# A change to a kernel

A Trainium2 kernel in raw Bass. Each change is traced through the code before it is run; then its result is given, and at the end why.

## The inputs

From the reference program:

~~~python
kernel_name = 'mk_seq_postln_d1_jaxref_r8_c4c50a'
~~~

The reference program's inputs, by name, type and shape:

~~~text
L0_attn_x: float32 [2, 1024, 256]
L0_attn_w_aq: float32 [4, 4, 256, 128]
L0_attn_w_ak: float32 [4, 256, 128]
L0_attn_w_av: float32 [4, 256, 128]
L0_attn_w_ao: float32 [4, 4, 128, 256]
L0_ffn_gate_w: float32 [256, 64]
L0_ffn_bias: float32 [64]
L0_ffn_w_gate: float32 [64, 256, 96]
L0_ffn_w_up: float32 [64, 256, 96]
L0_ffn_w_down: float32 [64, 96, 256]
L0_ffn_ws_gate: float32 [256, 96]
L0_ffn_ws_up: float32 [256, 96]
L0_ffn_ws_down: float32 [96, 256]
~~~

## The kernel

This version passes the check below. Parts that the changes do not touch are left out, as marked.

~~~python
from contextlib import ExitStack
import numpy as np
import concourse.bass as bass
from concourse import mybir
ALU = mybir.AluOpType
ACT = mybir.ActivationFunctionType
AX_X = mybir.AxisListType.X
F32 = mybir.dt.float32
F32R = mybir.dt.float32r
BF16 = mybir.dt.bfloat16
U32 = mybir.dt.uint32
P = 128
B, T, M = 2, 1024, 256
G, H, D = 4, 4, 128
NT = T // P
TILES = B * NT
MC = M // P
HD = H * D
NEG = -1e30
EPS = 1e-5
E, K, F = 64, 6, 96
EG, KG = 8, 4
SCALE = 2.5
CAP = 2 * (256 * K // E)
PAIRS = E // 2
HOMES = 28
SLOT_CUTS = (0, 2, 8, 14, 20, 26, PAIRS)
SLOT_CHUNKS = len(SLOT_CUTS) - 1
CHUNK_AT = {n: g for g, n in enumerate(SLOT_CUTS[:-1])}
EB = 6
TURNS = 3
TABLES = 2 * TURNS
HALF = P // 2
TOKENS = B * T
TABLE = TOKENS + P
FINAL = 8
PER_ROW = TOKENS // P // FINAL
W_AT, T_AT, ROW = M, M + E, M + E + 4
FAR = 1.0e5
ABOVE, GONE = 1e30, -3e38
SLOTS = E * HALF
USED = HALF + CAP
BLANKS = 4
UNITS = TILES * G
HEADS = UNITS * H
PTB = 3
LAG = 2
RING = 3
XB = 4
QB = 3
VF = 2
VS = NT - VF
PRE_BANKS = 8
BLOCKS = ["K", 0, 1, 2, 3, "V"]
CHUNK = 4
CHUNKS = TILES // CHUNK
CW = CHUNK * P
HT = T // CW
SETS = 3
HIGH_AT = {("xt", 2): ["V"], ("projv", 1): ["K"], ("projv", 2): [0], ("proj", 0, "K", 1, 0): [1],
           ("proj", 0, 0, 0, 0): [2], ("proj", 0, 0, 1, 0): [3]}
LOW_AT = {("xt", 2): ["V"], ("projv", 1): ["K"], ("projv", 2): [0], ("proj", 0, "K", 1, 0): [1],
          ("proj", 0, 0, 1, 0): [2], ("proj", 0, 1, 1, 0): [3]}
MISC_AT = ("projv", CHUNK)
BLOCKS_IN_TURN = ["V", "K", 0, 1, 2, 3]
def blocks(u):
    return u // G % NT + 1
BETWEEN = [
# ... lines 69 to 104 left out
    seq = [("xt", i) for i in range(CHUNK)] + [("projv", i) for i in range(CHUNK)]
# ... lines 106 to 119 left out
            if name != "K" and c >= 1:
                seq.append(("projv", c * CHUNK + name))
    return seq
KSPLIT_AT = [14, 16, 18, 20]
K_LOAD_AT = [(8, 2), (9, 2), (10, 2), (11, 2)]
BLANK_AT = [(c, name, 0, 1) for c in range(CHUNKS) for name in (0, 2)]
def schedule():
    seq, waiting = [], []
    def product():
        u, j = waiting.pop(0)
        seq.append(("pv", u, j))
        if j == blocks(u) - 1:
            seq.append(("omul", u))
            if 0 <= u - NT * G + 1 < G:
                seq.append(("vsplit", u - NT * G + 1))
    def lagging(n):
        u, h = divmod(n, H)
        for j in range(-(-h * blocks(u) // H), -(-(h + 1) * blocks(u) // H)):
            seq.append(("ptrans", u, j))
            waiting.append((u, j))
            if len(waiting) > LAG:
                product()
            yield j
    def drain(below):
        while waiting and waiting[0][0] < below:
            product()
    def misc(i, at):
        out = []
        for step, ahead, heads in BETWEEN:
            tile = i + ahead
            if heads[min(i % NT, len(heads) - 1)] != at or not 0 <= tile < TILES:
                continue
            out.append((step[0], tile) + step[1:])
        return out
    late = H + 1
    for n in range(HEADS):
        u, h = divmod(n, H)
        i, g = divmod(u, G)
        seq.append(("score", u, h))
        if h == 0 and 1 <= u < UNITS - 1:
            seq.append(("qsplit", u + 1))
        before = n - late
        first = True
        if before >= 0:
            for _ in lagging(before):
                if first:
                    seq.append(("exp", u, h))
                first = False
        if first:
            seq.append(("exp", u, h))
        if (g, h) == (1, 2):
            drain(i * G)
        if h == 1 and u in KSPLIT_AT:
            seq.append(("ksplit", 1, KSPLIT_AT.index(u)))
        seq += misc(i, n % (G * H))
    p = TILES - 1
    seq += [("pick", p - 1, 6), ("pick", p - 1, 7), ("count", p - 1), ("fit", p - 1), ("place", p - 1)]
    seq += [("scat", p - 1, n) for n in range(3)]
    for m in range(HEADS - late, HEADS):
        for _ in lagging(m):
            pass
    drain(UNITS)
    seq += [(s, p) for s in ("outproj", "yadd", "norm", "x1t", "x1lo", "rtr", "sig")] + [("pick", p, n) for n in range(8)]
    seq += [("count", p), ("fit", p), ("place", p)] + [("scat", p, n) for n in range(3)]
    seq += [(s, p) for s in ("shared", "ht", "htlo", "sd", "zadd")]
    return seq
PRE_RINGED = ("xt", "tab", "proj", "projv")
RINGED = ("ptrans", "outproj", "x1t", "rtr", "ht", "count", "sd")
# ... lines 188 to 201 left out
def both_stages():
    first, then = projections(), schedule()
    at = first.index(LAST[0])
    assert first[at:] == LAST
    seq = first[:at]
    for h, between in enumerate(((), LAST[:3], LAST[3:], ())):
        seq += then[2 * h:2 * h + 2] + list(between)
    return seq + then[2 * H:]
LAST = [("proj", CHUNKS - 1, 3, 1, 0), ("proj", CHUNKS - 1, 3, 1, 1), ("rope", CHUNKS - 1, 3, 1), ("projv", TILES - 1)]
SEQ = both_stages()
PLACE = ring_places(SEQ)
PRE_TURNS = [sum(r == n for r, _ in PLACE.values()) for n in range(PRE_BANKS)]
PT_AT = {s[1:]: n for n, s in enumerate(s for s in SEQ if s[0] == "ptrans")}
PT_ALL = len(PT_AT)
PS_AT = {k: n for n, k in enumerate(k for k in PT_AT if k[1] >= VF)}
PROJ_AT = {s: n for n, s in enumerate(s for s in SEQ if s[0] in ("proj", "projv"))}
PROJ_ALL = len(PROJ_AT)
ROPE_AT = {s[1:]: n for n, s in enumerate(s for s in SEQ if s[0] == "rope")}
NAMES = len(BLOCKS) - 1
def chunk_of(step):
    return step[1] // CHUNK if step[0] == "projv" else step[1]
def ropes_until(c, name):
    return ROPE_AT[(c, name, 1)] + 1
def build(nc, x, w_aq, w_ak, w_av, w_ao, gate_w, bias, w_gate, w_up, w_down, ws_gate, ws_up, ws_down,
          rope_cos, rope_sin, out):
    slot_rows = nc.dram_tensor("slot_rows", (E * HALF, ROW), F32, kind="Internal").ap()
    inverses = nc.dram_tensor("inverses", (2, P * H), F32, kind="Internal").ap()
    qk_rows = nc.dram_tensor("qk_rows", (NAMES * HD, TOKENS), F32, kind="Internal").ap()
    v_rows = nc.dram_tensor("v_rows", (VS * P, G * D), F32, kind="Internal").ap()
    sums = nc.dram_tensor("sums", (TABLES * TABLE, M), F32, kind="Internal").ap()
    xf = x.rearrange("b t m -> (b t) m")
    of = out.rearrange("b t m -> (b t) m")
    with ExitStack() as ctx:
        def sb(name, shape, dt, where=ctx):
            return where.enter_context(nc.sbuf_tensor(name, shape, dt))
        def sem(name):
            return ctx.enter_context(nc.semaphore(name))
# ... lines 239 to 256 left out
        wsd_hi = sb("wsd_hi", [F, M], F32R)
        wsd_lo = sb("wsd_lo", [F, M], F32R)
        att = ExitStack()
        kt = [sb("kt0", [P, G, 2, T], F32R, att)]
        v_sb = [sb("v0", [P, G, VF, D], F32, att)]
        raw = ExitStack()
        w_raw = sb("w_raw", [P, 6, H * MC * D], F32, raw)
        prods = [sb("prods2", [P, 2, 2, CW], F32, raw)]
        raw.close()
        kt.append(sb("kt1", [P, G, 2, T], F32R, att))
        v = sb("v", [P, G, 2, VS, D], F32R, att)
        pre = ExitStack()
        w_two = sb("w_two", [P, 6, 2, HD * MC], F32R, pre)
        prods = [sb(f"prods{n}", [P, 2, 2, CW], F32, pre) for n in range(2)] + prods
        v_out = sb("v_out", [P, HD], F32, pre)
        tab_raw = sb("tab_raw", [P, 2, NT, D // 2], F32, pre)
        tab = sb("tab", [P, 2, T], F32, pre)
        xt_hi = sb("xt_hi", [P, 2, MC, CW], F32R, pre)
        xt_lo = sb("xt_lo", [P, 2, MC, CW], F32R, pre)
        pre.close()
        q_raw = sb("q_raw", [P, QB, HD], F32, att)
        qt_hi = sb("qt_hi", [P, 2, HD], F32R, att)
        qt_lo = sb("qt_lo", [P, 2, HD], F32R, att)
        probs = sb("probs", [P, 2, H, T], F32, att)
        whole = ExitStack()
        pt = sb("pt", [P, PTB, HD], F32, whole)
        whole.close()
        pt_hi = sb("pt_hi", [P, PTB, HD], F32R, att)
        pt_lo = sb("pt_lo", [P, PTB, HD], F32R, att)
        ot = sb("ot", [P, G, HD], F32, att)
        x1t_hi = sb("x1t_hi", [P, MC, P], F32R, att)
        x1t_lo = sb("x1t_lo", [P, MC, P], F32R, att)
        wo = sb("wo", [P, G * H, M], F32, att)
        inv_row = sb("inv_row", [P, 2, HD], F32, att)
        y_sb = sb("y_sb", [P, M], F32, att)
        z_sb = sb("z_sb", [P, M], F32, att)
        ht_hi = sb("ht_hi", [F, P], F32R, att)
# ... lines 294 to 306 left out
        top8 = sb("top8", [P, 8], F32, att)
        slot8 = sb("slot8", [P, 8], F32, att)
        slot_u = sb("slot_u", [P, 2, 8], U32, att)
        v_sb.append(sb("v1", [P, G, VF, D], F32, att))
        x_sb = sb("x_sb", [P, XB, M], F32, att)
        row = sb("row", [P, 2, ROW], F32, att)
        inv_sum = sb("inv_sum", [P, 2, 32], F32, att)
# ... lines 314 to 325 left out
        exp = ExitStack()
# ... lines 327 to 346 left out
        s_ps = ctx.enter_context(nc.psum_tensor("s_ps", [P, 2, T], F32))
        o_ps = ctx.enter_context(nc.psum_tensor("o_ps", [P, 512], F32))
        ring = ctx.enter_context(nc.psum_tensor("ring", [P, RING, 512], F32))
        const_ready = sem("const_ready")
        ident_ready = sem("ident_ready")
        pool_own = sem("pool_own")
        w_loaded = [sem(f"w_loaded{n}") for n in range(6)]
        wo_loaded = sem("wo_loaded")
        wr_loaded = sem("wr_loaded")
        wsd_loaded = sem("wsd_loaded")
        table_loaded = sem("table_loaded")
        bias_loaded = sem("bias_loaded")
# ... lines 359 to 372 left out
        proj_ready = sem("proj_ready")
        rot_ready = sem("rot_ready")
        tab_ready = sem("tab_ready")
        rope_stored = [sem(f"rope_stored{n}") for n in range(2 * SETS)]
        k_loaded = sem("k_loaded")
        k_hi_ready = sem("k_hi_ready")
        k_ready = sem("k_ready")
# ... lines 380 to 388 left out
        scores_ready = sem("scores_ready")
# ... lines 390 to 392 left out
        pv_done = sem("pv_done")
# ... lines 394 to 396 left out
        o_ready = sem("o_ready")
        attn_ready = sem("attn_ready")
# ... lines 399 to 413 left out
        dve_own = sem("dve_own")
# ... lines 415 to 428 left out
        frs_ready = sem("frs_ready")
        nmr_ready = sem("nmr_ready")
        fout_ready = sem("fout_ready")
        exp_own = sem("exp_own")
        fin_own = sem("fin_own")
        out_stored = sem("out_stored")
        block = ctx.enter_context(nc.Block())
        def score_cols(n):
            few = blocks(n // H) <= 4
            start = 512 * (n // 2 % 2) if few else 0
            return slice(start, start + blocks(n // H) * P)
        def scores_used(n):
            few = blocks(n // H) <= 4 and (n < 2 or blocks((n - 2) // H) <= 4)
            return n - 3 if few else n - 1
        GATE_UP = 2 * 2 * MC * F
        def gate_up_weights(n, e, c):
            return wexp[:, n % HOMES, 0:GATE_UP].rearrange("p (e a c f) -> p e a c f", e=2, a=2, c=MC)[:, e, :, c, :]
        def down_weights(n, e):
            return wexp[0:F, n % HOMES, GATE_UP + e * M:GATE_UP + (e + 1) * M]
        def bytes_of(*tiles):
            return sum(int(np.prod(z.shape[1:])) * 4 for z in tiles)
        def weights(tile, name):
            if name == "V":
                return tile.rearrange("p (h c d) -> p c h d", h=H, c=MC)
            return tile.rearrange("p (c z x) -> p c z x", c=MC, z=2)
        def by_halves(tile, name, raw):
            if name == "V":
                return tile
            if raw:
                return tile.rearrange("p (h y d) -> p y h d", h=H, d=D // 2)
            return tile.rearrange("p (y h d) -> p y h d", h=H, d=D // 2)
        kt_hi, kt_lo = [z[:, :, 0, :] for z in kt], [z[:, :, 1, :] for z in kt]
        raw_misc = v_sb[1][:, :, :, :].rearrange("p g n d -> p (g n d)")
        raw_r = raw_misc[:, 0:2 * M].rearrange("p (c n) -> p c n", c=MC)
        raw_d = raw_misc[0:F, 2 * M:3 * M]
        rows_of = qk_rows.rearrange("(n z x) t -> n z x t", n=NAMES, z=2)
        def load_k(eng, b, g):
            for z in range(2):
                eng.dma_start(kt_lo[b][z * D // 2:(z + 1) * D // 2, g, :].bitcast(F32),
                              rows_of[0, z, g * D // 2:(g + 1) * D // 2, b * T:(b + 1) * T]).then_inc(k_loaded, 16)
        def rope_done(eng, c, name):
            for n in range(2 * SETS):
                eng.wait_ge(rope_stored[n], 16 * len(range(n // 2, ropes_until(c, name), SETS)))
        PASSES = ((0, 0), (0, 1), (1, 0))
        PROJ_PASSES = [(xp, wp, c) for xp, wp in ((0, 0), (1, 0), (0, 1)) for c in range(MC)]
        def read(eng, step):
            r, turn = PLACE[step]
            eng.wait_ge(ring_read[r], turn + 1)
        def reader(ins, step):
            ins.then_inc(ring_read[PLACE[step][0]], 1)
        def bank(step):
            r = PLACE[step][0]
            if r < 4:
                return s_ps[:, r // 2, r % 2 * 512:r % 2 * 512 + 512]
            return o_ps[:, :] if r == 4 else ring[:, (r - 5) % RING, :]
        def wide(ap, n):
            return ap.rearrange("p (a x) -> p a x", a=1).to_broadcast([P, n, ap.shape[1]])
        def used(eng, semaphore, n):
            if n > 0:
                eng.wait_ge(semaphore, n)
        def x_bank(n):
            return s_ps[:, 0, n % 2 * 512:n % 2 * 512 + MC * P]
        def gate_bank(n):
            return s_ps[:, 1, n % 2 * 512:n % 2 * 512 + 2 * F]
        def hidden_bank(n):
            return (o_ps[0:F, 0:P], ring[0:F, 2, 0:P])[n % 2]
        def down_bank(n):
            return ring[:, n % 2, 0:M]
        def sum_rows(c):
            if c % 2 == 1:
                return fsum[:, c, 0, :]
            return (ring[:, 0, :], ring[:, 1, :], ring[:, 2, :], o_ps[:, :])[c // 2]
# ... lines 501 to 505 left out
        def _(sp):
            def load_x(n):
                i = n % TILES
                sp.dma_start(x_sb[:, n % XB, :], xf[i * P:(i + 1) * P, :]).then_inc(x_loaded[n % XB], 16)
# ... lines 510 to 532 left out
            def load_v(g):
                sp.dma_start(v[:, g, 1, :, :].bitcast(F32),
                             v_rows[:, g * D:(g + 1) * D].rearrange("(n p) d -> p n d", p=P)
                             ).then_inc(v_loaded[g % 2], 16)
            def load_pair(n):
                k = n % HOMES
                for a, w in enumerate((w_gate, w_up)):
                    dst = wexp[:, k, 0:GATE_UP].rearrange("p (e a y) -> p e a y", e=2, a=2)[:, :, a, :]
                    sp.dma_start(dst, w[2 * n:2 * n + 2, :, :].rearrange("e (p c) f -> p e (c f)", c=MC)
                                 ).then_inc(experts_loaded[k], 16)
                sp.dma_start(wexp[0:F, k, GATE_UP:].rearrange("f (e m) -> f e m", e=2),
                             w_down[2 * n:2 * n + 2, :, :].rearrange("e f m -> f e m")
                             ).then_inc(experts_loaded[k], 16)
            homes = [0]
            def load_homes(*left, most=HOMES):
                there = min(bytes_of(*left) // bytes_of_home, HOMES, homes[0] + most)
                for n in range(homes[0], there):
                    load_pair(n)
                homes[0] = max(homes[0], there)
            def blank_sums(i):
                sp.dma_start(table_rows[i * P:(i + 1) * P, 1:, :],
                             blank[:, 0:M].rearrange("p (a r) -> p a r", a=1).to_broadcast([P, TABLES - 1, M])
                             ).then_inc(experts_blank, 16)
# ... lines 556 to 559 left out
            for s in SEQ:
# ... lines 561 to 563 left out
                if s[0] == "rope":
                    c, name, a = s[1:]
                    n = ROPE_AT[s[1:]]
                    for z in range(2):
                        sp.wait_ge(rot_ready, 2 * n + z + 1)
                        sp.dma_start(rows_of[BLOCKS.index(name), z, a * P:(a + 1) * P, c * CW:(c + 1) * CW],
                                     prods[n % SETS][:, z, 0, :]).then_inc(rope_stored[2 * (n % SETS) + z], 16)
                if s[0] == "score" and s[1:] in K_LOAD_AT:
                    load_k(sp, 1, K_LOAD_AT.index(s[1:]))
                if s[0] == "projv" and s[1] >= NT + VF:
                    j = s[1] - NT - VF
                    read(sp, s)
# ... lines 576 to 582 left out
                if s == ("score", 1, 0):
                    sp.wait_ge(xt_ready, TILES)
                    load_x(TILES - 1 + XB)
                    sp.wait_ge(proj_ready, PROJ_ALL)
                if s[0] == "x1t":
                    sp.wait_ge(var_ready, s[1] + 1)
                    if s[1] + XB < TILES:
                        load_x(TILES + s[1] + XB)
# ... lines 591 to 600 left out
                    sp.dma_start(inv_row[:, u % 2, :],
                                 inverses[u % 2:u % 2 + 1, :].to_broadcast([P, P * H])
                                 ).then_inc(inv_loaded[u % 2], 16)
                if s[0] == "omul" and 11 * G <= s[1] < UNITS - G:
                    sp.wait_ge(scores_ready, HEADS // B)
                    sp.wait_ge(pv_done, PT_ALL // B)
                    load_homes(kt[0], v_sb[0], most=1)
                for g in range(G):
                    if s == ("ptrans", UNITS - G + g, 0 if g else NT - 1):
                        sp.wait_ge(scores_ready, HEADS - H * (G - 1 - g))
                        load_homes(kt[0], v_sb[0], *[kt[1][:, 0, :, :]] * (g + 1))
                if s == ("omul", UNITS - 2):
                    sp.wait_ge(pv_done, PT_AT[(UNITS - 2, blocks(UNITS - 2) - 1)] + 1)
                    load_homes(kt[0], v_sb[0], kt[1], *[v[:, 0, :, :, :]] * (G - 1))
                if s == ("outproj", TILES - 1):
                    sp.wait_ge(pv_done, PT_ALL)
                    load_homes(kt[0], v_sb[0], kt[1], v, q_raw, qt_hi, qt_lo, probs, pt_hi, pt_lo)
                if s[0] == "zadd":
                    i = s[1]
                    read(sp, ("sd", i))
                    sp.dma_start(sums[i * P:(i + 1) * P, :], z_sb[:, :]).then_inc(z_stored, 16)
            sp.wait_ge(attn_ready, TILES)
            load_homes(kt[0], v_sb[0], kt[1], v, q_raw, qt_hi, qt_lo, probs, pt_hi, pt_lo, ot)
            sp.wait_ge(z_stored, 16 * TILES)
            for n in range(HOMES, PAIRS):
                sp.wait_ge(dn_ready, SLOT_CUTS[2] + 4 * (n - HOMES))
                load_pair(n)
            for n in range(TURNS):
# ... lines 629 to 637 left out
        def _(pool):
            own = [0]
            def link(ins):
                own[0] += 1
                ins.then_inc(pool_own, 1)
                pool.wait_ge(pool_own, own[0])
# ... lines 644 to 672 left out
            for s in SEQ:
                if s[0] == "rope":
# ... lines 675 to 677 left out
                    for z, op in enumerate((ALU.subtract, ALU.add)):
                        pool.tensor_tensor(pair[:, z, 0, :], pair[:, z, 0, :], pair[:, z, 1, :], op
                                           ).then_inc(rot_ready, 1)
                if s[0] == "ksplit" and s[1] == 1:
                    b, g = s[1:]
                    pool.wait_ge(k_hi_ready, G * b + g + 1)
                    pool.tensor_tensor(kt_lo[b][:, g, :], kt_lo[b][:, g, :].bitcast(F32), kt_hi[b][:, g, :].bitcast(F32),
                                       ALU.subtract).then_inc(k_ready, 1)
                if s[0] == "qsplit":
                    u = s[1]
# ... lines 688 to 690 left out
                if s[0] == "vsplit":
                    g = s[1]
                    pool.wait_ge(v_later_hi, g + 1)
                    pool.tensor_tensor(v[:, g, 1, :, :], v[:, g, 1, :, :].bitcast(F32), v[:, g, 0, :, :].bitcast(F32),
                                       ALU.subtract).then_inc(v_later, 1)
                if s[0] == "yadd":
                    pool.wait_ge(var_ready, s[1] + 1)
                    pool.tensor_tensor(rstd[:, :], var_eps[:, :], minus_half[:, :], ALU.pow).then_inc(rstd_ready, 1)
                if s[0] == "exp" and 1 <= s[1] <= G and s[2] == 1:
                    g = s[1] - 1
                    pool.wait_ge(proj_ready, PROJ_ALL)
                    pool.dma_start(wo[:, g * H:(g + 1) * H, :], w_ao[g].rearrange("h d m -> d h m")
                                   ).then_inc(wo_loaded, 16)
                if s[0] == "scat":
                    i, part = s[1:]
                    if i == part == 0:
# ... lines 707 to 730 left out
        def _(act):
            def split(hi, raw):
                return act.activation(hi, raw, ACT.Copy)
            def load_q(u):
                i, g = divmod(u, G)
                rope_done(act, i // CHUNK, g)
                for z in range(2):
                    src = rows_of[1 + g, z, :, i * P:(i + 1) * P].rearrange("(h d) t -> d h t", h=H)
                    act.dma_start(q_raw[z * D // 2:(z + 1) * D // 2, u % QB, :].rearrange("d (h t) -> d h t", h=H), src
                                  ).then_inc(q_loaded[u % QB], 16)
            for s in SEQ:
# ... lines 742 to 775 left out
                if kind == "vsplit":
                    g = s[1]
                    act.wait_ge(v_loaded[g % 2], 16 * (g // 2 + 1))
                    split(v[:, g, 0, :, :], v[:, g, 1, :, :].bitcast(F32)).then_inc(v_later_hi, 1)
                if kind == "ksplit":
                    b, g = s[1:]
                    act.wait_ge(k_loaded, 32 * G * (b + 1))
                    split(kt_hi[b][:, g, :], kt_lo[b][:, g, :].bitcast(F32)).then_inc(k_hi_ready, 1)
                if kind == "proj" and s[1:] in BLANK_AT:
                    n = BLANK_AT.index(s[1:])
                    act.wait_ge(const_ready, 1)
# ... lines 787 to 794 left out
                if s == ("proj", CHUNKS - 1, 1, 0, 0):
                    act.wait_ge(proj_ready, PROJ_AT[("proj", CHUNKS - 1, 0, 1, 1)] + 1)
                    for u in range(QB):
                        load_q(u)
                if kind == "qsplit":
                    u = s[1]
                    act.wait_ge(q_loaded[u % QB], 32 * (u // QB + 1))
                    used(act, scores_ready, H * (u - 1))
# ... lines 803 to 850 left out
            def load_slots(g):
                a, b = SLOT_CUTS[g:g + 2]
                act.dma_start(srow[:, a:b, :], slot_rows[a * P:b * P, :].rearrange("(n p) r -> p n r", p=P)
                              ).then_inc(srow_loaded[g], 16)
            for g in range(3):
                load_slots(g)
            def slots_in(n):
                act.wait_ge(st_ready, n + 1)
                used(act, gu_ready, n - 1)
                act.activation(sxt[:, n % 2, :, :], x_bank(n).rearrange("p (c s) -> p c s", c=MC),
                               ACT.Copy).then_inc(sxt_ready, 1)
            def gate_sig(n):
                act.wait_ge(gu_ready, n + 1)
                used(act, hid_e_ready, n - 1)
                act.activation(gsig[:, n % 2, :], gate_bank(n)[:, 0:F], ACT.Sigmoid).then_inc(gsig_ready, 1)
            def rows_out(n):
                act.wait_ge(dn_ready, n + 1)
                if n in CHUNK_AT:
                    act.wait_ge(slots_known, CHUNK_AT[n] + 1)
                used(act, erow_sent[(n - EB) % TURNS], 16 * ((n - EB) // TURNS + 1))
                act.activation(erow[:, n % EB, :], down_bank(n), ACT.Copy, scale=slot_w[:, n:n + 1]
                               ).then_inc(erow_ready, 1)
# ... lines 873 to 890 left out
        def _(pe):
            def begin(step):
                r, turn = PLACE[step]
                if turn >= 1:
                    pe.wait_ge(ring_read[r], turn)
                elif r >= PRE_BANKS:
                    pe.wait_ge(ring_read[r - RING], PRE_TURNS[r - RING])
            pe.wait_ge(ident_ready, 1)
            for s in SEQ:
# ... lines 900 to 935 left out
                if kind == "score":
# ... lines 937 to 945 left out
                    if heads_done > 0:
                        pe.wait_ge(probs_ready, heads_done)
                    q = [z[:, u % 2, h * P:(h + 1) * P] for z in (qt_hi, qt_lo)]
                    k = [z[i // NT][:, g, :] for z in (kt_hi, kt_lo)]
                    width, c = blocks(u) * P, score_cols(n).start
                    for a in range(0, width, 512):
                        e = min(a + 512, width)
# ... lines 953 to 967 left out
                if kind == "pv":
# ... lines 969 to 982 left out
                    else:
                        for vp, pp in PASSES:
                            ins = pe.matmul(o_ps[:, :], v[:, g, vp, j - VF, :], (pt_hi, pt_lo)[pp][:, n % PTB, :],
                                            start=False, stop=(last and vp == 1))
                    ins.then_inc(pv_done, 1)
                if kind == "outproj":
                    i = s[1]
                    pe.wait_ge(wo_loaded, 16 * G)
                    for h in range(G * H):
                        if h % H == 0:
                            pe.wait_ge(o_ready, G * i + h // H + 1)
                        ins = pe.matmul(bank(s)[:, 0:M], ot[:, h // H, (h % H) * P:(h % H + 1) * P], wo[:, h, :],
                                        start=(h == 0), stop=(h == G * H - 1))
                    ins.then_inc(attn_ready, 1)
                if kind == "x1t":
                    i = s[1]
# ... lines 999 to 1027 left out
            def slots_t(n):
                if n in CHUNK_AT:
                    pe.wait_ge(srow_loaded[CHUNK_AT[n]], 16)
                used(pe, sxt_ready, n - 1)
                xc = srow[:, n, 0:M].rearrange("t (p c) -> t c p", c=MC)
                for c in range(MC):
                    ins = pe.transpose(x_bank(n)[:, c * P:(c + 1) * P], xc[:, c, :], ident[:, :])
                ins.then_inc(st_ready, 1)
            def gate_up(n):
                pe.wait_ge(experts_loaded[n % HOMES], 48 * (n // HOMES + 1))
                pe.wait_ge(sxt_ready, n + 1)
                used(pe, hid_e_ready, n - 1)
                for e in range(2):
                    half = slice(e * HALF, (e + 1) * HALF)
                    for c in range(MC):
                        ins = pe.matmul(gate_bank(n)[half, :], sxt[:, n % 2, c, half], gate_up_weights(n, e, c),
                                        start=(c == 0), stop=(c == MC - 1))
                ins.then_inc(gu_ready, 1)
            def hidden_t(n):
                pe.wait_ge(hid_e_ready, n + 1)
                used(pe, hid_t_ready, n - 1)
                pe.transpose(hidden_bank(n), hid_e[:, n % 2, :], ident[:, :]).then_inc(htr_ready, 1)
            def down(n):
                pe.wait_ge(hid_t_ready, n + 1)
                used(pe, erow_ready, n - 1)
                for e in range(2):
                    half = slice(e * HALF, (e + 1) * HALF)
                    ins = pe.matmul(down_bank(n)[half, :], hid_t[:, n % 2, half], down_weights(n, e),
                                    start=True, stop=True)
                ins.then_inc(dn_ready, 1)
# ... lines 1058 to 1076 left out
        def _(dve):
            def low(lo, raw, hi):
                return dve.tensor_tensor(lo, raw, hi.bitcast(F32), ALU.subtract)
            links = [0]
            def later(ins):
                links[0] += 1
                ins.then_inc(dve_own, 1)
            def settled():
                dve.wait_ge(dve_own, links[0])
            def after(ins):
                later(ins)
                settled()
            def each(ap, n):
                return ap.rearrange("p (x a) -> p x a", a=1).to_broadcast([P, ap.shape[1], n])
            for s in SEQ:
# ... lines 1092 to 1120 left out
                    here = slice(c % HT * CW, (c % HT + 1) * CW)
                    dve.tensor_tensor(pair[:, 0, z, :], bank(s), tab[:, z, here], ALU.mult)
                    reader(dve.tensor_tensor(pair[:, 1, z, :], bank(s), tab[:, 1 - z, here], ALU.mult), s)
                if kind == "ksplit" and s[1] == 0:
                    g = s[2]
                    dve.wait_ge(k_hi_ready, g + 1)
                    low(kt_lo[0][:, g, :], kt_lo[0][:, g, :].bitcast(F32), kt_hi[0][:, g, :]).then_inc(k_ready, 1)
                if kind == "projv" and VF <= s[1] < NT:
                    j = s[1] - VF
                    dve.wait_ge(v_hi_ready, j + 1)
# ... lines 1131 to 1147 left out
                if kind == "omul":
                    u = s[1]
                    i, g = divmod(u, G)
                    dve.wait_ge(inv_loaded[u % 2], 16 * (u // 2 + 1))
                    dve.wait_ge(pv_done, PT_AT[(u, blocks(u) - 1)] + 1)
                    if i >= 1:
                        dve.wait_ge(attn_ready, i)
                    if u == 0:
                        dve.wait_ge(v_stored, 16 * VS)
                    dve.tensor_tensor(ot[:, g, :], o_ps[:, :], inv_row[:, u % 2, :], ALU.mult).then_inc(o_ready, 1)
                if kind == "yadd":
                    i, s = s[1], ("outproj", s[1])
                    dve.wait_ge(attn_ready, i + 1)
                    if i == 0:
                        dve.wait_ge(wo_loaded, 16 * G)
                    n = TILES + i
                    dve.wait_ge(x_loaded[n % XB], 16 * (n // XB + 1))
                    reader(dve.tensor_tensor(y_sb[:, :], bank(s)[:, 0:M], x_sb[:, n % XB, :], ALU.add), s)
# ... lines 1166 to 1255 left out
                                      ).then_inc(placed, 1)
            dve.wait_ge(placed, TILES)
            dve.tensor_copy(dve_cell[:, :], slot8[:, 0:1]).then_inc(attention_left, 1)
            links[0] = 0
            def step(ins):
                links[0] += 1
                ins.then_inc(exp_own, 1)
                dve.wait_ge(exp_own, links[0])
            def slots_of(g):
                a, b = SLOT_CUTS[g:g + 2]
                flat = srow[:, :, :].rearrange("p n r -> p (n r)")
                dve.wait_ge(srow_loaded[g], 16)
                for e in range(2):
                    half, first = slice(e * HALF, (e + 1) * HALF), a * ROW + W_AT + 2 * a + e
                    dve.tensor_copy(slot_w[half, a:b], flat[half, first:first + (b - a - 1) * (ROW + 2) + 1:ROW + 2])
                step(dve.scalar_tensor_tensor(goal_u[:, a:b], srow[:, a:b, T_AT], spare[:, 0:1], row_base[:, a:b],
                                              ALU.min, ALU.add))
                dve.tensor_copy(dve_cell[:, :], spare[:, :]).then_inc(slots_known, 1)
            def gated(n):
                dve.wait_ge(gsig_ready, n + 1)
                used(dve, htr_ready, n - 1)
                step(dve.tensor_tensor(gact[:, n % 2, :], gate_bank(n)[:, 0:F], gsig[:, n % 2, :], ALU.mult))
                dve.tensor_tensor(hid_e[:, n % 2, :], gate_bank(n)[:, F:], gact[:, n % 2, :], ALU.mult
                                  ).then_inc(hid_e_ready, 1)
            def hidden_in(n):
                dve.wait_ge(htr_ready, n + 1)
                used(dve, dn_ready, n - 1)
                dve.tensor_copy(hid_t[:, n % 2, :], hidden_bank(n)).then_inc(hid_t_ready, 1)
# ... lines 1284 to 1287 left out
                    slots_of(CHUNK_AT[n])
                if n >= 1:
                    hidden_in(n - 1)
            links[0] = 0
            def add(ins):
                links[0] += 1
                ins.then_inc(fin_own, 1)
                dve.wait_ge(fin_own, links[0])
            def shift(c):
                dve.wait_ge(frs_ready, c + 1)
                dve.scalar_tensor_tensor(nmr[:, c, :], fmv[:, c, :, 0], -1.0, frs[:, c, :], ALU.mult, ALU.mult
                                         ).then_inc(nmr_ready, 1)
            def spread(c):
                for r in range(PER_ROW):
                    ins = dve.bn_stats(fstats[:, r, :], sum_rows(c)[:, r * M:(r + 1) * M])
                add(ins)
                for r in range(PER_ROW):
                    ins = dve.bn_aggr(fmv[:, c, r, :], fstats[:, r, :])
                add(ins)
                dve.tensor_scalar(fve[:, c, :], fmv[:, c, :, 1], EPS, None, ALU.add).then_inc(fvar_ready, 1)
# ... lines 1308 to 1318 left out
_INS = ["L0_attn_x", "L0_attn_w_aq", "L0_attn_w_ak", "L0_attn_w_av", "L0_attn_w_ao", "L0_ffn_gate_w", "L0_ffn_bias",
        "L0_ffn_w_gate", "L0_ffn_w_up", "L0_ffn_w_down", "L0_ffn_ws_gate", "L0_ffn_ws_up", "L0_ffn_ws_down"]
def rope_tables():
    half = D // 2
    freqs = np.power(10000.0, -np.arange(half) / half).astype(np.float32)
    angles = (np.arange(T, dtype=np.float32)[:, None] * freqs[None, :]).astype(np.float64)
    scale = float(D) ** -0.25
    return (np.cos(angles) * scale).astype(np.float32), (np.sin(angles) * scale).astype(np.float32)
def kernel(**inputs):
# ... lines 1328 to 1333 left out
    for name, a in [(n, np.ascontiguousarray(inputs[n])) for n in _INS] + [("rope_cos", cos), ("rope_sin", sin)]:
        arrays[f"in_{name}_dram"] = a
        args.append(nc.dram_tensor(f"in_{name}_dram", a.shape, _mybir.dt.from_np(a.dtype), kind="ExternalInput").ap())
    args.append(nc.dram_tensor("out_0_dram", (B, T, M), F32, kind="ExternalOutput").ap())
# ... lines 1338 to 1341 left out
~~~

## The check

Each version is built for the chip and then run in the instruction-level simulator with its race detector on. The run must end, and the outputs must be finite and agree with the reference within bounds. A version can fail by a data race, a semaphore race, a deadlock, NaN or inf, wrong values, a read of memory that it has not written, or a refusal by the build. The simulator fills memory that was never written with NaN and refuses most reads of bytes that still belong to an earlier tile.

## Change 1, to the kernel above

~~~diff
--- before.py
+++ after.py
@@ -1,4 +1,5 @@
 from contextlib import ExitStack
+import itertools
 import numpy as np
 import concourse.bass as bass
 from concourse import mybir
@@ -120,14 +121,21 @@
             if name != "K" and c >= 1:
                 seq.append(("projv", c * CHUNK + name))
     return seq
-KSPLIT_AT = [14, 16, 18, 20]
-K_LOAD_AT = [(8, 2), (9, 2), (10, 2), (11, 2)]
+LAST_FIRST = NT * G - G
+KSPLIT_AT = [(LAST_FIRST + 2 + g, 0) for g in range(G - 1)] + [(LAST_FIRST + G + 1, 2)]
+WO_LOAD_AT = [("rope", 1, 1, 1), ("rope", 2, 0, 1), ("rope", 2, 3, 1), ("score", 1, 0)]
+WO_SPLIT_AT = [("proj", 1, 3, 0, 1), ("proj", 2, 2, 0, 1), ("proj", 3, "K", 1, 1), ("exp", 2, 2)]
 BLANK_AT = [(c, name, 0, 1) for c in range(CHUNKS) for name in (0, 2)]
 def schedule():
     seq, waiting = [], []
+    def osplit(u):
+        if ("osplit", u) not in seq:
+            seq.append(("osplit", u))
     def product():
         u, j = waiting.pop(0)
         seq.append(("pv", u, j))
+        if j == 0 and u >= 1:
+            osplit(u - 1)
         if j == blocks(u) - 1:
             seq.append(("omul", u))
             if 0 <= u - NT * G + 1 < G:
@@ -149,6 +157,8 @@
             tile = i + ahead
             if heads[min(i % NT, len(heads) - 1)] != at or not 0 <= tile < TILES:
                 continue
+            if step == ("outproj",):
+                osplit(tile * G + G - 1)
             out.append((step[0], tile) + step[1:])
         return out
     late = H + 1
@@ -169,8 +179,8 @@
             seq.append(("exp", u, h))
         if (g, h) == (1, 2):
             drain(i * G)
-        if h == 1 and u in KSPLIT_AT:
-            seq.append(("ksplit", 1, KSPLIT_AT.index(u)))
+        if (u, h) in KSPLIT_AT:
+            seq.append(("ksplit", 1, KSPLIT_AT.index((u, h))))
         seq += misc(i, n % (G * H))
     p = TILES - 1
     seq += [("pick", p - 1, 6), ("pick", p - 1, 7), ("count", p - 1), ("fit", p - 1), ("place", p - 1)]
@@ -179,6 +189,7 @@
         for _ in lagging(m):
             pass
     drain(UNITS)
+    osplit(UNITS - 1)
     seq += [(s, p) for s in ("outproj", "yadd", "norm", "x1t", "x1lo", "rtr", "sig")] + [("pick", p, n) for n in range(8)]
     seq += [("count", p), ("fit", p), ("place", p)] + [("scat", p, n) for n in range(3)]
     seq += [(s, p) for s in ("shared", "ht", "htlo", "sd", "zadd")]
@@ -257,19 +268,17 @@
         wsd_hi = sb("wsd_hi", [F, M], F32R)
         wsd_lo = sb("wsd_lo", [F, M], F32R)
         att = ExitStack()
-        kt = [sb("kt0", [P, G, 2, T], F32R, att)]
         v_sb = [sb("v0", [P, G, VF, D], F32, att)]
         raw = ExitStack()
         w_raw = sb("w_raw", [P, 6, H * MC * D], F32, raw)
-        prods = [sb("prods2", [P, 2, 2, CW], F32, raw)]
         raw.close()
-        kt.append(sb("kt1", [P, G, 2, T], F32R, att))
+        kt = sb("kt", [P, G, 2, T], F32R, att)
         v = sb("v", [P, G, 2, VS, D], F32R, att)
         pre = ExitStack()
         w_two = sb("w_two", [P, 6, 2, HD * MC], F32R, pre)
-        prods = [sb(f"prods{n}", [P, 2, 2, CW], F32, pre) for n in range(2)] + prods
+        prods = [sb(f"prods{n}", [P, 2, 2, CW], F32, pre) for n in (1, 2, 0)]
+        prods = prods[2:] + prods[:2]
         v_out = sb("v_out", [P, HD], F32, pre)
-        tab_raw = sb("tab_raw", [P, 2, NT, D // 2], F32, pre)
         tab = sb("tab", [P, 2, T], F32, pre)
         xt_hi = sb("xt_hi", [P, 2, MC, CW], F32R, pre)
         xt_lo = sb("xt_lo", [P, 2, MC, CW], F32R, pre)
@@ -283,11 +292,12 @@
         whole.close()
         pt_hi = sb("pt_hi", [P, PTB, HD], F32R, att)
         pt_lo = sb("pt_lo", [P, PTB, HD], F32R, att)
-        ot = sb("ot", [P, G, HD], F32, att)
+        ot_hi = sb("ot_hi", [P, G, HD], F32R, att)
+        ot_lo = sb("ot_lo", [P, G, HD], F32R, att)
+        inv_row = sb("inv_row", [P, 2, HD], F32, att)
+        ot_raw = sb("ot_raw", [P, 2, HD], F32, att)
         x1t_hi = sb("x1t_hi", [P, MC, P], F32R, att)
         x1t_lo = sb("x1t_lo", [P, MC, P], F32R, att)
-        wo = sb("wo", [P, G * H, M], F32, att)
-        inv_row = sb("inv_row", [P, 2, HD], F32, att)
         y_sb = sb("y_sb", [P, M], F32, att)
         z_sb = sb("z_sb", [P, M], F32, att)
         ht_hi = sb("ht_hi", [F, P], F32R, att)
@@ -307,6 +317,8 @@
         top8 = sb("top8", [P, 8], F32, att)
         slot8 = sb("slot8", [P, 8], F32, att)
         slot_u = sb("slot_u", [P, 2, 8], U32, att)
+        wo = sb("wo", [P, G, 2, H, M], F32R, att)
+        wo_raw = sb("wo_raw", [P, H, M], F32, att)
         v_sb.append(sb("v1", [P, G, VF, D], F32, att))
         x_sb = sb("x_sb", [P, XB, M], F32, att)
         row = sb("row", [P, 2, ROW], F32, att)
@@ -352,6 +364,10 @@
         pool_own = sem("pool_own")
         w_loaded = [sem(f"w_loaded{n}") for n in range(6)]
         wo_loaded = sem("wo_loaded")
+        wo_hi_ready = sem("wo_hi_ready")
+        wo_ready = sem("wo_ready")
+        ot_hi_ready = sem("ot_hi_ready")
+        ot_ready = sem("ot_ready")
         wr_loaded = sem("wr_loaded")
         wsd_loaded = sem("wsd_loaded")
         table_loaded = sem("table_loaded")
@@ -429,8 +445,6 @@
         frs_ready = sem("frs_ready")
         nmr_ready = sem("nmr_ready")
         fout_ready = sem("fout_ready")
-        exp_own = sem("exp_own")
-        fin_own = sem("fin_own")
         out_stored = sem("out_stored")
         block = ctx.enter_context(nc.Block())
         def score_cols(n):
@@ -457,14 +471,18 @@
             if raw:
                 return tile.rearrange("p (h y d) -> p y h d", h=H, d=D // 2)
             return tile.rearrange("p (y h d) -> p y h d", h=H, d=D // 2)
-        kt_hi, kt_lo = [z[:, :, 0, :] for z in kt], [z[:, :, 1, :] for z in kt]
+        kt_hi, kt_lo = kt[:, :, 0, :], kt[:, :, 1, :]
+        wo_hi, wo_lo = [wo[:, :, a, :, :] for a in range(2)]
+        tab_raw = wo_raw[:, :, :].rearrange("p h m -> p (h m)").rearrange("p (t n d) -> p t n d", t=2, n=NT)
+        def wo_at(g):
+            return (g + 1) % G
         raw_misc = v_sb[1][:, :, :, :].rearrange("p g n d -> p (g n d)")
         raw_r = raw_misc[:, 0:2 * M].rearrange("p (c n) -> p c n", c=MC)
         raw_d = raw_misc[0:F, 2 * M:3 * M]
         rows_of = qk_rows.rearrange("(n z x) t -> n z x t", n=NAMES, z=2)
         def load_k(eng, b, g):
             for z in range(2):
-                eng.dma_start(kt_lo[b][z * D // 2:(z + 1) * D // 2, g, :].bitcast(F32),
+                eng.dma_start(kt_lo[z * D // 2:(z + 1) * D // 2, g, :].bitcast(F32),
                               rows_of[0, z, g * D // 2:(g + 1) * D // 2, b * T:(b + 1) * T]).then_inc(k_loaded, 16)
         def rope_done(eng, c, name):
             for n in range(2 * SETS):
@@ -568,8 +586,6 @@
                         sp.wait_ge(rot_ready, 2 * n + z + 1)
                         sp.dma_start(rows_of[BLOCKS.index(name), z, a * P:(a + 1) * P, c * CW:(c + 1) * CW],
                                      prods[n % SETS][:, z, 0, :]).then_inc(rope_stored[2 * (n % SETS) + z], 16)
-                if s[0] == "score" and s[1:] in K_LOAD_AT:
-                    load_k(sp, 1, K_LOAD_AT.index(s[1:]))
                 if s[0] == "projv" and s[1] >= NT + VF:
                     j = s[1] - NT - VF
                     read(sp, s)
@@ -584,6 +600,7 @@
                     sp.wait_ge(xt_ready, TILES)
                     load_x(TILES - 1 + XB)
                     sp.wait_ge(proj_ready, PROJ_ALL)
+                    sp.wait_ge(rot_ready, 2 * len(ROPE_AT))
                 if s[0] == "x1t":
                     sp.wait_ge(var_ready, s[1] + 1)
                     if s[1] + XB < TILES:
@@ -601,26 +618,33 @@
                     sp.dma_start(inv_row[:, u % 2, :],
                                  inverses[u % 2:u % 2 + 1, :].to_broadcast([P, P * H])
                                  ).then_inc(inv_loaded[u % 2], 16)
-                if s[0] == "omul" and 11 * G <= s[1] < UNITS - G:
-                    sp.wait_ge(scores_ready, HEADS // B)
-                    sp.wait_ge(pv_done, PT_ALL // B)
-                    load_homes(kt[0], v_sb[0], most=1)
+                if s in WO_LOAD_AT:
+                    g = WO_LOAD_AT.index(s)
+                    sp.wait_ge(tab_ready, 2 * HT)
+                    used(sp, wo_ready, g)
+                    sp.dma_start(wo_raw[:, :, :], w_ao[g].rearrange("h d m -> d h m")).then_inc(wo_loaded, 16)
+                if s[0] == "ptrans" and LAST_FIRST <= s[1] < LAST_FIRST + G and s[2] == 0:
+                    g = s[1] - LAST_FIRST
+                    sp.wait_ge(scores_ready, H * (s[1] + 1))
+                    used(sp, k_ready, G + g if g else 0)
+                    load_k(sp, 1, g)
                 for g in range(G):
                     if s == ("ptrans", UNITS - G + g, 0 if g else NT - 1):
                         sp.wait_ge(scores_ready, HEADS - H * (G - 1 - g))
-                        load_homes(kt[0], v_sb[0], *[kt[1][:, 0, :, :]] * (g + 1))
+                        load_homes(v_sb[0], *[kt[:, 0, :, :]] * (g + 1))
                 if s == ("omul", UNITS - 2):
                     sp.wait_ge(pv_done, PT_AT[(UNITS - 2, blocks(UNITS - 2) - 1)] + 1)
-                    load_homes(kt[0], v_sb[0], kt[1], *[v[:, 0, :, :, :]] * (G - 1))
+                    load_homes(v_sb[0], kt, *[v[:, 0, :, :, :]] * (G - 1))
                 if s == ("outproj", TILES - 1):
                     sp.wait_ge(pv_done, PT_ALL)
-                    load_homes(kt[0], v_sb[0], kt[1], v, q_raw, qt_hi, qt_lo, probs, pt_hi, pt_lo)
+                    load_homes(v_sb[0], kt, v, q_raw, qt_hi, qt_lo, probs, pt_hi, pt_lo)
                 if s[0] == "zadd":
                     i = s[1]
                     read(sp, ("sd", i))
                     sp.dma_start(sums[i * P:(i + 1) * P, :], z_sb[:, :]).then_inc(z_stored, 16)
             sp.wait_ge(attn_ready, TILES)
-            load_homes(kt[0], v_sb[0], kt[1], v, q_raw, qt_hi, qt_lo, probs, pt_hi, pt_lo, ot)
+            load_homes(v_sb[0], kt, v, q_raw, qt_hi, qt_lo, probs, pt_hi, pt_lo, ot_hi, ot_lo, inv_row, ot_raw)
+            assert homes[0] == HOMES
             sp.wait_ge(z_stored, 16 * TILES)
             for n in range(HOMES, PAIRS):
                 sp.wait_ge(dn_ready, SLOT_CUTS[2] + 4 * (n - HOMES))
@@ -681,7 +705,7 @@
                 if s[0] == "ksplit" and s[1] == 1:
                     b, g = s[1:]
                     pool.wait_ge(k_hi_ready, G * b + g + 1)
-                    pool.tensor_tensor(kt_lo[b][:, g, :], kt_lo[b][:, g, :].bitcast(F32), kt_hi[b][:, g, :].bitcast(F32),
+                    pool.tensor_tensor(kt_lo[:, g, :], kt_lo[:, g, :].bitcast(F32), kt_hi[:, g, :].bitcast(F32),
                                        ALU.subtract).then_inc(k_ready, 1)
                 if s[0] == "qsplit":
                     u = s[1]
@@ -696,11 +720,15 @@
                 if s[0] == "yadd":
                     pool.wait_ge(var_ready, s[1] + 1)
                     pool.tensor_tensor(rstd[:, :], var_eps[:, :], minus_half[:, :], ALU.pow).then_inc(rstd_ready, 1)
-                if s[0] == "exp" and 1 <= s[1] <= G and s[2] == 1:
-                    g = s[1] - 1
-                    pool.wait_ge(proj_ready, PROJ_ALL)
-                    pool.dma_start(wo[:, g * H:(g + 1) * H, :], w_ao[g].rearrange("h d m -> d h m")
-                                   ).then_inc(wo_loaded, 16)
+                if s == WO_SPLIT_AT[G - 1]:
+                    pool.wait_ge(wo_hi_ready, G)
+                    pool.tensor_tensor(wo_lo[:, wo_at(G - 1), :, :], wo_raw[:, :, :],
+                                       wo_hi[:, wo_at(G - 1), :, :].bitcast(F32), ALU.subtract).then_inc(wo_ready, 1)
+                if s[0] == "osplit":
+                    u = s[1]
+                    pool.wait_ge(ot_hi_ready, u + 1)
+                    pool.tensor_tensor(ot_lo[:, u % G, :], ot_raw[:, u % 2, :], ot_hi[:, u % G, :].bitcast(F32),
+                                       ALU.subtract).then_inc(ot_ready, 1)
                 if s[0] == "scat":
                     i, part = s[1:]
                     if i == part == 0:
@@ -779,8 +807,8 @@
                     split(v[:, g, 0, :, :], v[:, g, 1, :, :].bitcast(F32)).then_inc(v_later_hi, 1)
                 if kind == "ksplit":
                     b, g = s[1:]
-                    act.wait_ge(k_loaded, 32 * G * (b + 1))
-                    split(kt_hi[b][:, g, :], kt_lo[b][:, g, :].bitcast(F32)).then_inc(k_hi_ready, 1)
+                    act.wait_ge(k_loaded, 32 * (G + b * (g + 1)))
+                    split(kt_hi[:, g, :], kt_lo[:, g, :].bitcast(F32)).then_inc(k_hi_ready, 1)
                 if kind == "proj" and s[1:] in BLANK_AT:
                     n = BLANK_AT.index(s[1:])
                     act.wait_ge(const_ready, 1)
@@ -796,6 +824,18 @@
                     act.wait_ge(proj_ready, PROJ_AT[("proj", CHUNKS - 1, 0, 1, 1)] + 1)
                     for u in range(QB):
                         load_q(u)
+                if s in WO_SPLIT_AT:
+                    g = WO_SPLIT_AT.index(s)
+                    act.wait_ge(wo_loaded, 16 * (g + 1))
+                    if g == G - 1:
+                        act.wait_ge(proj_ready, PROJ_ALL)
+                    split(wo_hi[:, wo_at(g), :, :], wo_raw[:, :, :]).then_inc(wo_hi_ready, 1)
+                if kind == "osplit":
+                    u = s[1]
+                    act.wait_ge(o_ready, u + 1)
+                    if u >= G:
+                        act.wait_ge(attn_ready, u // G)
+                    split(ot_hi[:, u % G, :], ot_raw[:, u % 2, :]).then_inc(ot_hi_ready, 1)
                 if kind == "qsplit":
                     u = s[1]
                     act.wait_ge(q_loaded[u % QB], 32 * (u // QB + 1))
@@ -946,7 +986,7 @@
                     if heads_done > 0:
                         pe.wait_ge(probs_ready, heads_done)
                     q = [z[:, u % 2, h * P:(h + 1) * P] for z in (qt_hi, qt_lo)]
-                    k = [z[i // NT][:, g, :] for z in (kt_hi, kt_lo)]
+                    k = [z[:, g, :] for z in (kt_hi, kt_lo)]
                     width, c = blocks(u) * P, score_cols(n).start
                     for a in range(0, width, 512):
                         e = min(a + 512, width)
@@ -987,12 +1027,15 @@
                     ins.then_inc(pv_done, 1)
                 if kind == "outproj":
                     i = s[1]
-                    pe.wait_ge(wo_loaded, 16 * G)
-                    for h in range(G * H):
-                        if h % H == 0:
-                            pe.wait_ge(o_ready, G * i + h // H + 1)
-                        ins = pe.matmul(bank(s)[:, 0:M], ot[:, h // H, (h % H) * P:(h % H + 1) * P], wo[:, h, :],
-                                        start=(h == 0), stop=(h == G * H - 1))
+                    if i == 0:
+                        pe.wait_ge(wo_ready, G)
+                    for op, wp, g, h in itertools.chain(itertools.product((0,), range(2), range(G), range(H)),
+                                                        itertools.product((1,), (0,), range(G), range(H))):
+                        if wp == h == 0:
+                            pe.wait_ge((ot_hi_ready, ot_ready)[op], G * i + g + 1)
+                        ins = pe.matmul(bank(s)[:, 0:M], (ot_hi, ot_lo)[op][:, g, h * P:(h + 1) * P],
+                                        (wo_hi, wo_lo)[wp][:, wo_at(g), h, :], start=(op == wp == g == h == 0),
+                                        stop=(op == 1 and g == G - 1 and h == H - 1))
                     ins.then_inc(attn_ready, 1)
                 if kind == "x1t":
                     i = s[1]
@@ -1121,10 +1164,14 @@
                     here = slice(c % HT * CW, (c % HT + 1) * CW)
                     dve.tensor_tensor(pair[:, 0, z, :], bank(s), tab[:, z, here], ALU.mult)
                     reader(dve.tensor_tensor(pair[:, 1, z, :], bank(s), tab[:, 1 - z, here], ALU.mult), s)
+                if s in WO_SPLIT_AT[:G - 1]:
+                    g = WO_SPLIT_AT.index(s)
+                    dve.wait_ge(wo_hi_ready, g + 1)
+                    low(wo_lo[:, wo_at(g), :, :], wo_raw[:, :, :], wo_hi[:, wo_at(g), :, :]).then_inc(wo_ready, 1)
                 if kind == "ksplit" and s[1] == 0:
                     g = s[2]
                     dve.wait_ge(k_hi_ready, g + 1)
-                    low(kt_lo[0][:, g, :], kt_lo[0][:, g, :].bitcast(F32), kt_hi[0][:, g, :]).then_inc(k_ready, 1)
+                    low(kt_lo[:, g, :], kt_lo[:, g, :].bitcast(F32), kt_hi[:, g, :]).then_inc(k_ready, 1)
                 if kind == "projv" and VF <= s[1] < NT:
                     j = s[1] - VF
                     dve.wait_ge(v_hi_ready, j + 1)
@@ -1150,16 +1197,16 @@
                     i, g = divmod(u, G)
                     dve.wait_ge(inv_loaded[u % 2], 16 * (u // 2 + 1))
                     dve.wait_ge(pv_done, PT_AT[(u, blocks(u) - 1)] + 1)
-                    if i >= 1:
-                        dve.wait_ge(attn_ready, i)
+                    used(dve, ot_ready, u - 1)
                     if u == 0:
                         dve.wait_ge(v_stored, 16 * VS)
-                    dve.tensor_tensor(ot[:, g, :], o_ps[:, :], inv_row[:, u % 2, :], ALU.mult).then_inc(o_ready, 1)
+                    dve.tensor_tensor(ot_raw[:, u % 2, :], o_ps[:, :], inv_row[:, u % 2, :], ALU.mult
+                                      ).then_inc(o_ready, 1)
                 if kind == "yadd":
                     i, s = s[1], ("outproj", s[1])
                     dve.wait_ge(attn_ready, i + 1)
                     if i == 0:
-                        dve.wait_ge(wo_loaded, 16 * G)
+                        dve.wait_ge(wo_ready, G)
                     n = TILES + i
                     dve.wait_ge(x_loaded[n % XB], 16 * (n // XB + 1))
                     reader(dve.tensor_tensor(y_sb[:, :], bank(s)[:, 0:M], x_sb[:, n % XB, :], ALU.add), s)
@@ -1256,11 +1303,10 @@
                                       ).then_inc(placed, 1)
             dve.wait_ge(placed, TILES)
             dve.tensor_copy(dve_cell[:, :], slot8[:, 0:1]).then_inc(attention_left, 1)
-            links[0] = 0
             def step(ins):
                 links[0] += 1
-                ins.then_inc(exp_own, 1)
-                dve.wait_ge(exp_own, links[0])
+                ins.then_inc(dve_own, 1)
+                dve.wait_ge(dve_own, links[0])
             def slots_of(g):
                 a, b = SLOT_CUTS[g:g + 2]
                 flat = srow[:, :, :].rearrange("p n r -> p (n r)")
@@ -1288,11 +1334,10 @@
                     slots_of(CHUNK_AT[n])
                 if n >= 1:
                     hidden_in(n - 1)
-            links[0] = 0
             def add(ins):
                 links[0] += 1
-                ins.then_inc(fin_own, 1)
-                dve.wait_ge(fin_own, links[0])
+                ins.then_inc(dve_own, 1)
+                dve.wait_ge(dve_own, links[0])
             def shift(c):
                 dve.wait_ge(frs_ready, c + 1)
                 dve.scalar_tensor_tensor(nmr[:, c, :], fmv[:, c, :, 0], -1.0, frs[:, c, :], ALU.mult, ALU.mult
~~~

### Trace

1. The diff, in order.
 - Schedule: `KSPLIT_AT` becomes (30,0), (31,0), (32,0), (33,2); `WO_LOAD_AT`, `WO_SPLIT_AT` and `osplit` steps are new.
 - SBUF: one `kt`, three `prods` in `pre`, `ot` split into `ot_hi`/`ot_lo`/`ot_raw`, `wo` as F32R pairs, `wo_raw` aliased by `tab_raw`.
 - Semaphores: `wo_hi_ready`, `wo_ready`, `ot_hi_ready`, `ot_ready` added; `exp_own` and `fin_own` removed.
 - SP: K load moved, wo loads added, a `rot_ready` wait added, `load_homes` lists changed.
 - Pool, Act, DVE: the splits. PE: `outproj` in three passes.
 - DVE: `omul` writes `ot_raw`; `step` and `add` use `dve_own`.

2. Space. Before: v0 4 K, two kt 64 K, v 24 K, q to pt_lo 58 K, ot 8 K, x1t 2 K, wo 16 K, inv_row 4 K, y and z 2 K, which is 182 K plus the unseen small tiles S. After: 4 + 32 + 24 + 58 + 16 + 4 + 4 + 2 + 2 + wo 32 + wo_raw 4 = 182 K plus S. The total is unchanged, so space does not refuse it.

3. Can one `kt` be reloaded for batch 1? Group g is last read by unit 28+g. SP at `("ptrans", 28+g, 0)` waits `scores_ready` at 116, 120, 124, 128, which covers every score of that unit. Matmuls complete in program order by the Trainium skill's TensorE page, so those reads are over. Act rewrites `kt_hi` only after `k_loaded`, hence after that wait.

4. Do two K loads share `k_loaded` in flight? The skill's DMA page warns of such a mix. Load g waits `k_ready >= 4+g` for g >= 1, so split g-1 is complete first. Act waits 160, 192, 224, 256, each met by exactly one pair of loads.

5. Does that chain cycle? `late` is 5, so `("ptrans", u, 0)` falls at score (u+1, 1). Load 0 sits at (29,1), split 0 at (30,0); load 1 at (30,1), split 1 at (31,0); load 2 at (31,1), split 2 at (32,0); load 3 at (32,1), split 3 at (33,2). Units 32 to 35 first read groups 0 to 3, each after its split. PE's own `k_ready` wait is left out; a per-group count fits, while a wait for all eight at unit 32 would hang.

6. K for batch 0 now lands on `w_raw`: raw is 4 K to 28 K, kt 4 K to 36 K. The K load needs chunk 1's K rope, and PE reaches chunk 1 only after chunk 0 block 3, whose weights are the last split from `w_raw`. The printed `LOW_AT` ends at `("proj", 0, 1, 1, 0)`, inside chunk 0. The load line itself is not shown; a wait for that rope would order it.

7. Offsets after v. Pre: w_two 0-48 K, prods1 48-56, prods2 56-64, prods0 64-72, v_out 72-74, tab 74-82, xt_hi 82-90, xt_lo 90-98. Attention: pt_hi 46-52, pt_lo 52-58, ot_hi 58-66, ot_lo 66-74, inv_row 74-78, ot_raw 78-82, x1t 82-84, y and z to 86, S, then wo. The list is [p1,p2,p0], rotated to [p0,p1,p2]; names match indices.

8. `inv_row` on `tab`: DVE rope products read `tab`. The new `sp.wait_ge(rot_ready, 2 * len(ROPE_AT))` at (1,0) follows those products through Pool. The old `inv_row` lay on xt and relied on the adjacent `proj_ready` wait, so the load is after this point. `ot_raw` is written after `inv_loaded`, which carries the same order.

9. `ot_hi`/`ot_lo` on prods2, prods0 and v_out: `omul` 0 waits `v_stored`, closing v_out. Completion of the last rope-store DMA reads rests on a hidden wait before the pt splits, which already sat on prods memory; `rope_done` covers all six semaphores, but whether it is that wait is not shown. This remains open.

10. `wo` on xt_lo: slot 1 begins at 94 K + S, clear of 98 K if S >= 4 K. The former v1 began at 90 K + S against a pre end of 94 K, giving the same condition for storage used during projections. Slot 0, written for g=3, waits `proj_ready` at `PROJ_ALL`. S tiles beyond their first 4 K may newly lie on xt; those printed (`top8`, `slot8`, `slot_u`) serve routing, which comes later. The others are not shown.

11. `wo_raw` has 4096 bytes and `tab_raw` needs 2·8·64·4 = 4096. Wo loads wait `tab_ready` at 4, then `wo_ready` at g: one in flight. Load positions precede splits: rope (1,1,1) before proj (1,3,0,1); (2,0,1) before (2,2,0,1); (2,3,1) before (3,"K",1,1); score (1,0) before exp (2,2). Pool's last `wo_lo` follows `wo_hi_ready` 4.

12. `osplit`: `osplit(u-1)` follows pv(u,0), hence omul(u-1); before `outproj` it is forced, and appended ahead of `out`. Act waits `o_ready` u+1. Reuse of `ot_raw[u%2]` waits `ot_ready` u-1: u=2 waits 1, u=63 waits 62. Reuse of `ot_hi` waits `attn_ready` u//G; u=4 waits 1, u=63 waits 15. Pool's write of `ot_lo` follows Act. The old omul had the same attn wait earlier in the sequence, so a later one adds no cycle.

13. `outproj`: 48 matmuls; start is true only at the first, stop only at op 1, g 3, h 3. Passes are hi·hi, hi·lo, lo·hi. For i=0, g=3 the waits are `ot_hi_ready` 4 and `ot_ready` 4. `wo_at` is used on both sides. Operands are F32R written by split or subtraction, and 256 columns fit a bank.

14. Homes are 1280·4 = 5120 bytes. v0, kt, v to pt_lo give 120832; plus 16384 + 4096 + 4096 = 145408, or 28 homes, so the assert holds. The removed `pv_done` wait for v0 is replaced by `scores_ready` 244: batch 0 pv precedes those scores in PE order. The final wait `attn_ready` 16 covers ot_hi, ot_lo, ot_raw and inv_row.

15. `dve_own` keeps counting with `links` no longer reset, so each wait equals the total of increments.

16. No fault follows from the printed lines. The riskiest new access is Act's `ot_hi` write over prods2 and prods0, whose full guard is hidden; the K reload closes by `sp.wait_ge(scores_ready, H * (s[1] + 1))` with the `k_ready` wait. The forecast is a pass, with a data race as the main alternative.

Verdict before the run: it passes the check (chance of passing: 77 in 100).

### Result

The version passed the check. It also gave the right result on a Trainium2 chip.

## Why change 1 passed

A near version deadlocked:

~~~text
DeadlockException: Deadlock detected!
simulate(): machine quiescent with 5 timeline(s) still parked — deadlock:
  Core 0: PE is stuck at I-12908 (EventSemaphore, just before kernel.py:1084): experts_loaded26 (Sem223) is 0 and must be >= 48. Nothing found on this core adds to it.
  Core 0: DVE is stuck at I-16336 (EventSemaphore, just before kernel.py:1321): gsig_ready (Sem234) is 26 and must be >= 27. ACT I-5510 (Activation, kernel.py:903) would add 1, but comes 1 instruction after I-5509, where ACT is stuck; 5 more instructions would add to it.
[cut]
~~~

From that version to this one:

~~~diff
--- before.py
+++ after.py
@@ -295,7 +295,8 @@
         ot_hi = sb("ot_hi", [P, G, HD], F32R, att)
         ot_lo = sb("ot_lo", [P, G, HD], F32R, att)
+        inv_row = sb("inv_row", [P, 2, HD], F32, att)
+        ot_raw = sb("ot_raw", [P, 2, HD], F32, att)
         x1t_hi = sb("x1t_hi", [P, MC, P], F32R, att)
         x1t_lo = sb("x1t_lo", [P, MC, P], F32R, att)
-        inv_row = sb("inv_row", [P, 2, HD], F32, att)
         y_sb = sb("y_sb", [P, M], F32, att)
         z_sb = sb("z_sb", [P, M], F32, att)
@@ -317,5 +318,4 @@
         slot8 = sb("slot8", [P, 8], F32, att)
         slot_u = sb("slot_u", [P, 2, 8], U32, att)
-        ot_raw = sb("ot_raw", [P, 2, HD], F32, att)
         wo = sb("wo", [P, G, 2, H, M], F32R, att)
         wo_raw = sb("wo_raw", [P, H, M], F32, att)
@@ -601,4 +601,5 @@
                     load_x(TILES - 1 + XB)
                     sp.wait_ge(proj_ready, PROJ_ALL)
+                    sp.wait_ge(rot_ready, 2 * len(ROPE_AT))
                 if s[0] == "x1t":
                     sp.wait_ge(var_ready, s[1] + 1)
@@ -643,5 +644,6 @@
                     sp.dma_start(sums[i * P:(i + 1) * P, :], z_sb[:, :]).then_inc(z_stored, 16)
             sp.wait_ge(attn_ready, TILES)
-            load_homes(v_sb[0], kt, v, q_raw, qt_hi, qt_lo, probs, pt_hi, pt_lo, ot_hi, ot_lo)
+            load_homes(v_sb[0], kt, v, q_raw, qt_hi, qt_lo, probs, pt_hi, pt_lo, ot_hi, ot_lo, inv_row, ot_raw)
+            assert homes[0] == HOMES
             sp.wait_ge(z_stored, 16 * TILES)
             for n in range(HOMES, PAIRS):
~~~

The tight place is the count of expert homes. With one `kt`, the memory free at the end shrank, and `there = min(bytes_of(*left) // bytes_of_home, HOMES, homes[0] + most)` turns bytes into homes. A pair needs 1280 fp32 values, 5120 bytes. `v_sb[0]`, `kt`, `v` up to `pt_lo` give 120832 bytes; `ot_hi` and `ot_lo` bring 137216, which is 26 homes. The next SP loop starts at `range(HOMES, PAIRS)`, that is at pair 28, so in the near version pairs 26 and 27 had no load at all. Its message says so: `experts_loaded26` "is 0 and must be >= 48. Nothing found on this core adds to it". PE stood before `gate_up(26)`, and DVE waited for `gsig_ready` 27 behind it.

The passing version puts `inv_row` and `ot_raw` directly after `ot_lo` and adds both to the last `load_homes`: 8192 more bytes, 145408 in all, 28 homes. `assert homes[0] == HOMES` turns a shortfall into a build error. `sp.wait_ge(attn_ready, TILES)` stands before those loads, after the last `outproj` and so after its `omul` and `osplit`.

The rule comes from the code: every pair below `HOMES` must be loaded before the loop that starts there. The message confirms it.

The trace in hindsight. Step 14 decided it: 145408 bytes over 5120 is 28 homes, recounted, with the `assert` checked. The trace ranked the `ot_hi` write over `prods` as riskiest, while the near run broke at the home count that step 14 had closed. Steps 5, 6, 9 and 10 rested on left-out lines: PE's `k_ready` wait, the batch 0 K load, the guard of the `prods` memory and the small tiles S. The passing run shows that those hidden places raised no error in the simulator; the correct chip result agrees for that run, but does not prove every order there.

To carry over. When buffers are removed or moved in memory that a later phase reuses, divide the freed contiguous bytes by the home size and check that the count reaches the constant where the next load loop starts.
